# A change to a kernel

A Trainium2 kernel in raw Bass for eight cores. Each change is traced through the code before it is run; then its result is given, and at the end why.

## The inputs

From the reference program:

~~~python
kernel_name = 'mk_seq_postln_d1_jaxref_1024_b21275'
def setup_inputs(seed: int = 0):
    np.random.seed(seed)
    _w = jnp.asarray
    def _L0_attn_setup():
        import jax, jax.numpy as jnp
        import numpy as np
        B, S, D, K = (4, 4096, 1024, 64)
        key = jax.random.key(seed)
        kx, kq, kk, kv, ko = jax.random.split(key, 5)
        scale = 1.0 / np.sqrt(D)
        return {'x': jax.random.normal(kx, (B, S, D), dtype=jnp.float32), 'Wq': jax.random.uniform(kq, (K, D), dtype=jnp.float32, minval=-scale, maxval=scale), 'Wk': jax.random.uniform(kk, (K, D), dtype=jnp.float32, minval=-scale, maxval=scale), 'Wv': jax.random.uniform(kv, (K, D), dtype=jnp.float32, minval=-scale, maxval=scale), 'Wo': jax.random.uniform(ko, (D, K), dtype=jnp.float32, minval=-1.0 / np.sqrt(K), maxval=1.0 / np.sqrt(K))}
    _L0_attn_in = _L0_attn_setup()
    def _L0_ffn_setup():
        import jax, jax.numpy as jnp
        import numpy as np
        B, S, H, E, K, F = (4, 2048, 1024, 8, 512, 4096)
        key = jax.random.key(seed)
        k0, k1, k2, k3 = jax.random.split(key, 4)
        sc = lambda d: 1.0 / np.sqrt(d).astype(np.float32)
        return {'x': jax.random.normal(k0, (B, S, H), jnp.float32), 'Wg': jax.random.normal(k1, (E, H), jnp.float32) * sc(H), 'W1': jax.random.normal(k2, (E, H, F), jnp.float32) * sc(H), 'b1': jnp.zeros((E, F), jnp.float32), 'W2': jax.random.normal(k3, (E, F, H), jnp.float32) * sc(F), 'b2': jnp.zeros((E, H), jnp.float32)}
    _L0_ffn_in = _L0_ffn_setup()
    _d = {
        "L0_attn_x": _L0_attn_in["x"],
        "L0_attn_Wq": _L0_attn_in["Wq"],
        "L0_attn_Wk": _L0_attn_in["Wk"],
        "L0_attn_Wv": _L0_attn_in["Wv"],
        "L0_attn_Wo": _L0_attn_in["Wo"],
        "L0_ffn_Wg": _L0_ffn_in["Wg"],
        "L0_ffn_W1": _L0_ffn_in["W1"],
        "L0_ffn_b1": _L0_ffn_in["b1"],
        "L0_ffn_W2": _L0_ffn_in["W2"],
        "L0_ffn_b2": _L0_ffn_in["b2"],
    }
    _x0 = _d["L0_attn_x"]
    _d["L0_attn_x"] = jax.random.normal(jax.random.fold_in(jax.random.key(seed), 1), (8, 2048, 1024), dtype=_x0.dtype)
    del _x0
    return _d
~~~

## The kernel

This version passes the check below. Parts that the changes do not touch are left out, as marked.

~~~python
import numpy as np
import ml_dtypes
import concourse.bass as bass
import concourse.mybir as mybir
from concourse.bass_utils import run_bass_kernel_spmd
from contextlib import ExitStack
F32 = mybir.dt.float32
BF16 = mybir.dt.bfloat16
I32 = mybir.dt.int32
AF = mybir.ActivationFunctionType
ALU = mybir.AluOpType
IOA = bass.IndirectOffsetOnAxis
AX = mybir.AxisListType.X
S = 2048
D = 1024
HT = 8
E = 8
F = 4096
FT = 32
QD = 64
KSEL = 512
NCH = S // 128
NG = 4
NS = KSEL // 128
EPS = 1e-5
ROUNDS = 10
RING = 14
NPC = 16
T_FFN = FT + 2 * (3 + NS)
V_FFN = 2 * NS
S_ORDER = [[0, 1, 2, 3], [2, 3, 0, 1]]
AM_OFF = [0, 512, 896, 1152]
EARLY = 6
def piece_done(gi):
    e, k = divmod(gi, NPC)
    if k < 8:
        return e * T_FFN + 4 * (k + 1)
    hh, q = divmod(k - 8, 4)
    base = e * T_FFN + FT + hh * (3 + NS)
    return base + (q + 1 if q < 3 else 3 + NS)
def out_done(e, hh, i):
    return e * T_FFN + FT + hh * (3 + NS) + 3 + i + 1
def build_program():
    nc = bass.Bass("TRN2", target_bir_lowering=False)
    def din(name, shape, dt=F32):
        return nc.dram_tensor(name, shape, dt, kind="ExternalInput").ap()
# ... lines 47 to 59 left out
    out_d = nc.dram_tensor("out", [S, D], F32, kind="ExternalOutput").ap()
    x1acc = nc.dram_tensor("x1acc", [S, D], F32, kind="Internal").ap()
    x1bf = nc.dram_tensor("x1bf", [S, D], BF16, kind="Internal").ap()
    with ExitStack() as st_:
        def sb(name, shape, dt=F32):
            return st_.enter_context(nc.sbuf_tensor(name, shape, dt))
        def sem(name):
            return st_.enter_context(nc.semaphore(name))
# ... lines 68 to 71 left out
        outsb = sb("outsb", [128, NS, D], F32)
        pick_a = sb("pick_a", [128, NCH, 128], BF16)
        def h1T(k_):
            return big0[:, k_ * KSEL:(k_ + 1) * KSEL]
# ... lines 76 to 79 left out
        def two_slots(i):
            return ring[:, i:i + 2, :].rearrange("p s f -> p (s f)").bitcast(F32)
        xn = [outsb[:]] + [two_slots(i).rearrange("p (c d) -> p c d", d=D)
                           for i in (8, 10, 12)]
        x2 = ring[:, 0:8, :].rearrange("p s f -> p (s f)").bitcast(F32).rearrange(
# ... lines 85 to 114 left out
        kbias = sb("kbias", [1, 128], BF16)
        ones_b = sb("ones_b", [1, 128], BF16)
        deneps = sb("deneps", [128, NCH])
        rden = sb("rden", [128, NCH])
# ... lines 119 to 153 left out
        gsum = sb("gsum", [128, NS])
        G2 = [sb(f"G{i}", [128, NS]) for i in range(2)]
        idx2 = [sb(f"idx{i}", [128, NS], I32) for i in range(2)]
        b1f = sb("b1f", [128, E, FT])
        b2bf2 = [sb(f"b2bf{i}", [1, D], BF16) for i in range(2)]
        cb = sb("cb_s", [128, 1060], BF16)
        cf = sb("cf_s", [128, 138])
# ... lines 161 to 164 left out
        before = cb[:, 768:896]
# ... lines 166 to 169 left out
        C_EPS = cf[:, 136:137]
        C_NEG = cf[0:QD, 137:138]
# ... lines 172 to 176 left out
        bank = [st_.enter_context(nc.psum_tensor(f"bank{i}", [128, 512], F32))
# ... lines 178 to 182 left out
        ps_ex = [bank[5][:].bitcast(BF16), bank[6][:].bitcast(BF16)]
        PS4 = [bank[2], bank[3], bank[0], bank[1]]
        s_wkvq = sem("s_wkvq")
        s_xT = [sem(f"s_xT{g}") for g in range(NG)]
        s_xn = [sem(f"s_xn{g}") for g in range(NG)]
        s_cst = sem("s_cst")
        s_wsm = sem("s_wsm")
# ... lines 190 to 212 left out
        s_numb = sem("s_numb")
        s_st = sem("s_st")
        s_kvs = sem("s_kvs")
        s_gd = sem("s_gd")
        s_lgx = sem("s_lgx")
        s_del = sem("s_del")
        s_x1p = sem("s_x1p")
        s_sq = sem("s_sq")
        s_var = sem("s_var")
        s_ln = sem("s_ln")
        s_rstd = sem("s_rstd")
        s_nmr = sem("s_nmr")
        s_lgm = sem("s_lgm")
        s_esm = sem("s_esm")
        s_sm = sem("s_sm")
        s_norm = sem("s_norm")
        s_x1b = sem("s_x1b")
        s_x1st = sem("s_x1st")
        s_probT = sem("s_probT")
        s_cnt = sem("s_cnt")
        s_sum = sem("s_sum")
        s_tot = sem("s_tot")
        s_base = sem("s_base")
        s_slot = sem("s_slot")
        s_slotT = sem("s_slotT")
        s_pick = sem("s_pick")
        s_disp = sem("s_disp")
        s_idx = sem("s_idx")
        s_gat = sem("s_gat")
        s_ext = sem("s_ext")
        s_exe = sem("s_exe")
        s_wld = [sem(f"s_wld{i}") for i in range(RING)]
        s_b2p = [sem("s_b2a"), sem("s_b2b")]
        s_tffn = sem("s_tffn")
        s_vffn = sem("s_vffn")
        s_affn = sem("s_affn")
        s_gsc = sem("s_gsc")
        s_x2ld = [sem(f"s_x2ld{i}") for i in range(NCH)]
        s_var2 = sem("s_var2")
        s_ln2 = sem("s_ln2")
        s_rstd2 = sem("s_rstd2")
        s_shift2 = sem("s_shift2")
        s_norm2 = sem("s_norm2")
        s_ost = sem("s_ost")
        s_vself = sem("s_vself")
        block = st_.enter_context(nc.Block())
        @block.sync
        def _(sync):
            def load_xT(g):
                if g >= 2:
                    sync.wait_ge(s_gx, g - 1)
                sync.dma_start(out=xTf[g % 2].rearrange("p k t -> p (k t)"),
                               in_=xT_d[g]).then_inc(s_xT[g], 16)
            def load_xn(g):
                sync.dma_start(
                    out=xn[g],
                    in_=x_d[512 * g:512 * (g + 1), :].rearrange("(c p) d -> p c d", p=128),
                ).then_inc(s_xn[g], 16)
            sync.dma_start(out=wkvq_f, in_=wkvq_d).then_inc(s_wkvq, 16)
            load_xT(0)
            load_xT(1)
            load_xn(0)
            load_xT(2)
            load_xn(1)
            load_xT(3)
            load_xn(2)
            load_xn(3)
            for g in range(NG):
                sync.wait_ge(s_norm, 4 * (g + 1))
                sync.dma_start(
                    out=x1acc[512 * g:512 * (g + 1), :].rearrange("(c p) d -> p c d", p=128),
                    in_=xn[g]).then_inc(s_x1st, 16)
            sync.wait_ge(s_gsc, 16 * NS * E)
            for c in range(NCH):
                sync.dma_start(out=x2[:, c, :],
                               in_=x1acc[128 * c:128 * (c + 1), :]).then_inc(s_x2ld[c], 16)
            for c in range(NCH):
                sync.wait_ge(s_norm2, c + 1)
                sync.dma_start(out=out_d[128 * c:128 * (c + 1), :],
                               in_=x2[:, c, :]).then_inc(s_ost, 16)
            sync.wait_ge(s_ost, 16 * NCH)
        @block.gpsimd
        def _(gpsimd):
            def wload(gi):
                e, k = divmod(gi, NPC)
                if gi >= RING:
                    gpsimd.wait_ge(s_tffn, piece_done(gi - RING))
                src = w1_d[e, k] if k < 8 else w2_d[e, (k - 8) // 4, (k - 8) % 4]
                gpsimd.dma_start(out=ring[:, gi % RING, :],
                                 in_=src).then_inc(s_wld[gi % RING], 16)
            def gathers(e):
                gpsimd.wait_ge(s_idx, e + 1)
                if e > 0:
                    gpsimd.wait_ge(s_ext, NS * e)
                for sN in range(NS):
                    gpsimd.indirect_dma_start(
                        exg[:, sN, :], None,
                        x1bf, IOA(idx2[e % 2][:, sN:sN + 1], 0),
                    ).then_inc(s_gat, 16)
            def b2load(e):
                if e >= 2:
                    gpsimd.wait_ge(s_tffn, out_done(e - 2, 1, NS - 1))
                gpsimd.dma_start(out=b2bf2[e % 2][:],
                                 in_=b2_d[e:e + 1, :]).then_inc(s_b2p[e % 2], 16)
            def scatter_adds(e):
                if e > 0:
                    gpsimd.wait_ge(s_gsc, 16 * NS * e)
                gpsimd.wait_ge(s_vffn, e * V_FFN + V_FFN)
                for sN in range(NS):
                    gpsimd.indirect_dma_start(
                        x1acc, IOA(idx2[e % 2][:, sN:sN + 1], 0),
                        outsb[:, sN, :], None,
                        compute_op=ALU.add,
                    ).then_inc(s_gsc, 16)
            gpsimd.wait_ge(s_woT, 16)
            gpsimd.tensor_copy(woT_b, woT_f).then_inc(s_woTb, 1)
            b2load(0)
            b2load(1)
            for g in range(NG):
                gpsimd.wait_ge(s_nmr, g + 1)
                for c in range(4 * g, 4 * g + 4):
                    gpsimd.tensor_scalar(xn[g][:, c % 4, :], xn[g][:, c % 4, :],
                                         rstd1[:, c:c + 1], nmr1[:, c:c + 1],
                                         ALU.mult, ALU.add).then_inc(s_norm, 1)
                gpsimd.wait_ge(s_norm, 4 * (g + 1))
                gpsimd.dma_start(
                    out=x1bf[512 * g:512 * (g + 1), :].rearrange("(c p) d -> p c d", p=128),
                    in_=xn[g]).then_inc(s_x1b, 16)
                if g == 1:
                    gpsimd.wait_ge(s_xn[3], 16)
                if g >= 1:
                    wload(2 * g - 2)
                    wload(2 * g - 1)
            gpsimd.wait_ge(s_x1b, 16 * NG)
            gathers(0)
            wload(6)
            wload(7)
            gpsimd.wait_ge(s_x1st, 16 * NG)
            for gi in range(8, RING):
                wload(gi)
            for gi in range(RING, E * NPC):
                e, k = divmod(gi - RING, NPC)
                wload(gi)
                if k == 0 and e > 0:
                    scatter_adds(e - 1)
                if k == 3 and e + 1 < E:
                    gathers(e + 1)
                if k == 12 and e + 2 < E:
                    b2load(e + 2)
            scatter_adds(E - 1)
        @block.tensor
        def _(tensor):
            def t_kvq(g):
                xb = xTb[g % 2]
                tensor.wait_ge(s_xTb, g + 1)
                if g > 0:
                    tensor.wait_ge(s_feat, 2 * g - 1)
                    tensor.wait_ge(s_vb, g)
                tensor.matmul(bank[0][:], kbias[:], one_row[:], start=True, stop=False)
                for kt in range(HT):
                    mm = tensor.matmul(bank[0][:], wkvq_b[:, kt, 0:128], xb[:, kt, :],
                                       start=False, stop=(kt == HT - 1))
                mm.then_inc(s_kv, 1)
                if g > 0:
                    tensor.wait_ge(s_feat, 2 * g)
                tensor.matmul(bank[1][0:QD, :], ones_b[0:1, 0:QD], one_row[:],
                              start=True, stop=False)
                for kt in range(HT):
                    mm = tensor.matmul(bank[1][0:QD, :], wkvq_b[:, kt, 128:192], xb[:, kt, :],
                                       start=False, stop=(kt == HT - 1))
                mm.then_inc(s_q, 1)
            def t_gate(g):
                if g > 0:
                    tensor.wait_ge(s_part, g)
                for kt in range(HT):
                    r = 32 * (kt % 4)
                    mm = tensor.matmul(bank[2][r:r + 32, :], wg_c[:, kt, :],
                                       xTf[g % 2][:, kt, :],
                                       start=(kt < 4), stop=(kt >= 4))
                mm.then_inc(s_gx, 1)
            tensor.wait_ge(s_init, 1)
            tensor.wait_ge(s_wb, 1)
            t_kvq(0)
            tensor.wait_ge(s_wgs, 1)
            tensor.matmul(bank[7][:, 0:32], mean_w, wg_s[:],
                          start=True, stop=True).then_inc(s_wgm, 1)
            tensor.wait_ge(s_wgc, 1)
            for kt in range(HT):
                mm = tensor.matmul(bank[7][0:QD, 64:72], woN_f[:, kt, :], wg_c[:, kt, 0:E],
                                   start=(kt == 0), stop=(kt == HT - 1))
            mm.then_inc(s_gw, 1)
            t_gate(0)
            for g in range(NG):
                tensor.wait_ge(s_feat, 2 * g + 2)
                tensor.wait_ge(s_vb, g + 1)
                if g > 0:
                    tensor.wait_ge(s_lgx, g)
                else:
                    tensor.wait_ge(s_gwe, 1)
                    tensor.wait_ge(s_cst, 48)
                for c in range(4):
                    mm = tensor.transpose(kvt_ps[:, 128 * c:128 * (c + 1)],
                                          KVb[:, 128 * c:128 * (c + 1)], identb)
                mm.then_inc(s_kvt, 1)
                if g > 0:
                    tensor.wait_ge(s_x1p, 4 * g - 1)
                for j in range(4):
# ... lines 420 to 422 left out
                    tensor.matmul(bank[3 + j % 2][:, 0:n], KVb[0:QD, 128 * j:128 * (j + 1)],
                                  Qb[g % 2][:, 128 * j:512],
                                  start=True, stop=True).then_inc(s_am, 1)
                if g + 1 < NG:
                    t_kvq(g + 1)
                    t_gate(g + 1)
                if g > 0:
                    tensor.wait_ge(s_x1p, 4 * g)
                    tensor.wait_ge(s_kvs, g)
                    tensor.matmul(bank[5][0:QD + 1, :], kv_b[:], Qb[g % 2],
                                  start=True, stop=False)
                tensor.wait_ge(s_kvts, g + 1)
                tensor.wait_ge(s_amb, 4 * g + 4)
                for j in range(4):
                    n = 128 * (4 - j)
                    mm = tensor.matmul(bank[5][0:QD + 1, 128 * j:512], kvt[:, j, 64:129],
                                       amb[:, AM_OFF[j]:AM_OFF[j] + n],
                                       start=(g == 0 and j == 0), stop=(j == 3))
                mm.then_inc(s_num, 1)
                for c in range(4):
                    mm = tensor.matmul(bank[7][0:QD, 0:QD + 1], kvt[:, c, 0:QD],
                                       kvt[:, c, 64:129], start=(c == 0), stop=(c == 3))
                mm.then_inc(s_st, 1)
                tensor.wait_ge(s_kvs, g + 1)
                tensor.wait_ge(s_numf, g + 1)
                tensor.wait_ge(s_part, g + 1)
                for c in range(4):
                    tensor.matmul(gd_ps[:, c, :], num_f[:, 128 * c:128 * (c + 1)], gw_e[:],
                                  start=True, stop=True)
                    mm = tensor.matmul(xg_ps[:, c, :], part[g % 2][:, 128 * c:128 * (c + 1)],
                                       sel32, start=True, stop=True)
                mm.then_inc(s_gd, 1)
                tensor.wait_ge(s_numb, g + 1)
                if g == 0:
                    tensor.wait_ge(s_woTb, 1)
                for c in range(4):
                    if c >= 2:
                        tensor.wait_ge(s_x1p, 4 * g + c - 1)
                    b = 3 if c % 2 == 0 else 5
                    tensor.matmul(bank[b][:], num_b[:, 128 * c:128 * (c + 1)],
                                  woT_b[:, 0:512], start=True, stop=True)
                    tensor.matmul(bank[b + 1][:], num_b[:, 128 * c:128 * (c + 1)],
                                  woT_b[:, 512:1024], start=True, stop=True).then_inc(s_del, 1)
            tensor.wait_ge(s_sm, NG)
            tensor.transpose(bank[2][:, 0:128], sm_sb[:].rearrange("p c e -> p (c e)"),
                             identf).then_inc(s_probT, 1)
            for r in range(ROUNDS):
                tensor.wait_ge(s_cnt, r + 1)
                tensor.matmul(bank[3][:, 0:8], same, cnt[:],
                              start=True, stop=True).then_inc(s_sum, 1)
            tensor.wait_ge(s_tot, 1)
            tensor.matmul(bank[3][:, 0:2], before, tot[:], start=True, stop=True)
            tensor.matmul(bank[3][:, 2:4], same, tot[:],
                          start=True, stop=True).then_inc(s_base, 1)
            tensor.wait_ge(s_slot, 1)
            tensor.transpose(bank[2][:, 0:128], slot_t, identf).then_inc(s_slotT, 1)
            def t_dispatch(e):
                tensor.wait_ge(s_pick, e + 1)
                for c in range(NCH):
                    mm = tensor.matmul(ps_gd, pick_a[:, c, :],
                                       pay[:, c, :, :].rearrange("p s v -> p (s v)"),
                                       start=(c == 0), stop=(c == NCH - 1))
                mm.then_inc(s_disp, 1)
            def t_exT(e, sN):
                if sN == 0:
                    tensor.wait_ge(s_gat, 16 * NS * (e + 1))
                if NS * e + sN >= 2:
                    tensor.wait_ge(s_exe, NS * e + sN - 1)
                for kt in range(HT):
                    mm = tensor.transpose(ps_ex[sN % 2][:, 128 * kt:128 * (kt + 1)],
                                          exg[:, sN, 128 * kt:128 * (kt + 1)], identb)
                mm.then_inc(s_ext, 1)
            t_dispatch(0)
            for sN in range(NS):
                t_exT(0, sN)
            for e in range(E):
                AB = e * FT
                VB = e * V_FFN
                tensor.wait_ge(s_exe, NS * (e + 1))
                for g8 in range(8):
                    if g8 == 2 and e + 1 < E:
                        t_dispatch(e + 1)
                    gi = e * NPC + g8
                    tensor.wait_ge(s_wld[gi % RING], 16 * (gi // RING + 1))
                    for jj in range(4):
                        kk = g8 * 4 + jj
                        if AB + kk - 1 > 0:
                            tensor.wait_ge(s_affn, AB + kk - 1)
                        if kk < 2 and e > 0:
                            tensor.wait_ge(s_vffn, VB - 4 + kk + 1)
                        for kt in range(HT):
                            mm = tensor.matmul(bank[kk % 2][:],
                                               slot[gi % RING][:, kt, 128 * jj:128 * (jj + 1)],
                                               exT2[e % 2][:, kt * KSEL:(kt + 1) * KSEL],
                                               start=(kt == 0), stop=(kt == HT - 1))
                        mm.then_inc(s_tffn, 1)
                tensor.wait_ge(s_b2p[e % 2], 16 * (e // 2 + 1))
                if e > 0:
                    tensor.wait_ge(s_vffn, VB)
                for hh in range(2):
                    for q in range(4):
                        gi = e * NPC + 8 + 4 * hh + q
                        tensor.wait_ge(s_wld[gi % RING], 16 * (gi // RING + 1))
                        if hh == 0:
                            tensor.wait_ge(s_affn, AB + 8 * (q + 1))
                        for i in range(NS):
                            sN = S_ORDER[hh][i] if q == 3 else i
                            if hh == 0 and q == 0 and sN == 2:
                                tensor.wait_ge(s_affn, AB + FT)
                            if hh == 1 and q == 0:
                                tensor.wait_ge(s_vffn, VB + sN + 1)
                            for f in range(8):
                                mm = tensor.matmul(PS4[sN][:],
                                                   h1T(8 * q + f)[:, 128 * sN:128 * (sN + 1)],
                                                   slot[gi % RING][:, f, :],
                                                   start=(q == 0 and f == 0), stop=False)
                            if q == 3:
                                mm = tensor.matmul(PS4[sN][:], ones_b[:],
                                                   b2bf2[e % 2][0:1, 512 * hh:512 * (hh + 1)],
                                                   start=False, stop=True)
                                mm.then_inc(s_tffn, 1)
                        if q < 3:
                            mm.then_inc(s_tffn, 1)
                        if hh == 1 and e + 1 < E:
                            t_exT(e + 1, q)
        @block.vector
        def _(vector):
            vcnt = [0]
            def vg(ins):
                ins.then_inc(s_vself, 1)
                vcnt[0] += 1
                vector.wait_ge(s_vself, vcnt[0])
            def cast_xT(g):
                vector.wait_ge(s_xT[g], 16)
                if g >= 2:
                    vector.wait_ge(s_q, g - 1)
                vector.tensor_copy(xTb[g % 2], xTf[g % 2]).then_inc(s_xTb, 1)
            def feats(g):
                vector.wait_ge(s_exp, 2 * g + 1)
                if g > 0:
                    vector.wait_ge(s_am, 4 * g)
                vector.scalar_tensor_tensor(KVb[0:QD, :], exp_k, 1.0, bank[0][0:QD, :],
                                            ALU.min, ALU.max).then_inc(s_feat, 1)
                vector.wait_ge(s_exp, 2 * g + 2)
                vector.scalar_tensor_tensor(Qb[g % 2], exp_q, 1.0, bank[1][0:QD, :],
                                            ALU.min, ALU.max).then_inc(s_feat, 1)
            def stats_a(g):
                cs = slice(4 * g, 4 * g + 4)
                vg(vector.tensor_tensor(mean1[:, cs], sums[:, cs, 0], sums[:, cs, 1], ALU.add))
                vg(vector.tensor_scalar_mul(mean1[:, cs], mean1[:, cs], 1.0 / D))
                vg(vector.tensor_tensor(msq1[:, cs], mean1[:, cs], mean1[:, cs], ALU.mult))
                vector.wait_ge(s_sq, 4 * g + 4)
                vector.scalar_tensor_tensor(var1[:, cs], ssq[:, cs], 1.0 / D, msq1[:, cs],
                                            ALU.mult, ALU.subtract).then_inc(s_var, 1)
            def stats_b(g):
                cs = slice(4 * g, 4 * g + 4)
                vector.wait_ge(s_rstd, g + 1)
                vector.scalar_tensor_tensor(nmr1[:, cs], mean1[:, cs], -1.0, rstd1[:, cs],
                                            ALU.mult, ALU.mult).then_inc(s_nmr, 1)
                vg(vector.tensor_tensor(
                    lg[:, cs, :], lgx[:, cs, :],
                    rstd1[:, cs].unsqueeze(2).broadcast_to((128, 4, E)), ALU.mult))
                vg(vector.reduce_max(lmax[:, cs].unsqueeze(2), lg[:, cs, :], AX))
                vector.tensor_tensor(
# ... lines 587 to 589 left out
            def stats_c(g):
                cs = slice(4 * g, 4 * g + 4)
                vector.wait_ge(s_esm, g + 1)
                vg(vector.reduce_sum(esum[:, cs].unsqueeze(2), e_sb[:, cs, :], AX))
                vg(vector.reciprocal(erec[:, cs], esum[:, cs]))
                vector.tensor_tensor(
                    sm_sb[:, cs, :], e_sb[:, cs, :],
                    erec[:, cs].unsqueeze(2).broadcast_to((128, 4, E)),
                    ALU.mult).then_inc(s_sm, 1)
            vector.memset(one_row[:], 1.0)
            vector.memset(ones_b[:], 1.0)
            vector.memset(kbias[:, 0:QD], 1.0)
            vector.memset(kbias[:, QD:128], 0.0)
# ... lines 603 to 625 left out
            vector.wait_ge(s_cst, 48)
            for g in range(NG):
                cs = slice(4 * g, 4 * g + 4)
                for j in range(4):
                    n = 128 * (4 - j)
                    vector.wait_ge(s_am, 4 * g + j + 1)
                    vector.tensor_tensor(amb[:, AM_OFF[j]:AM_OFF[j] + n],
                                         bank[3 + j % 2][:, 0:n], cmask[:, 0:n],
                                         ALU.mult).then_inc(s_amb, 1)
                if g > 0:
                    stats_b(g - 1)
                if g + 1 < NG:
                    feats(g + 1)
                vector.wait_ge(s_numf, g + 1)
                vector.tensor_copy(num_b, num_f[0:QD, :]).then_inc(s_numb, 1)
                vector.wait_ge(s_st, g + 1)
                vg(vector.tensor_tensor(state_f[:], state_f[:], bank[7][0:QD, 0:QD + 1],
                                        ALU.add))
                vector.tensor_copy(kv_b[:], state_f[:]).then_inc(s_kvs, 1)
                vector.wait_ge(s_gd, g + 1)
                vg(vector.tensor_scalar_add(deneps[:, cs].unsqueeze(2), gd_ps[:, :, 8:9], 1e-6))
                vg(vector.reciprocal(rden[:, cs], deneps[:, cs]))
                vg(vector.tensor_tensor(
                    gdr[:, cs, :], gd_ps[:, :, 0:E],
                    rden[:, cs].unsqueeze(2).broadcast_to((128, 4, E)), ALU.mult))
                vector.tensor_tensor(lgx[:, cs, :], gdr[:, cs, :], xg_ps,
                                     ALU.add).then_inc(s_lgx, 1)
                vector.wait_ge(s_xn[g], 16)
                for c in range(4):
                    cc = 4 * g + c
                    b = 3 if c % 2 == 0 else 5
                    vector.wait_ge(s_del, cc + 1)
                    vector.scalar_tensor_tensor(
                        xn[g][:, c, 0:512], bank[b][:], rden[:, cc:cc + 1],
                        xn[g][:, c, 0:512], ALU.mult, ALU.add,
                        accum_out=sums[:, cc, 0:1])
                    vector.scalar_tensor_tensor(
                        xn[g][:, c, 512:1024], bank[b + 1][:], rden[:, cc:cc + 1],
                        xn[g][:, c, 512:1024], ALU.mult, ALU.add,
                        accum_out=sums[:, cc, 1:2]).then_inc(s_x1p, 1)
                if g + 2 < NG:
                    cast_xT(g + 2)
                if g > 0:
                    stats_c(g - 1)
                vector.wait_ge(s_x1p, 4 * g + 4)
                stats_a(g)
            stats_b(NG - 1)
            stats_c(NG - 1)
            vector.wait_ge(s_sm, NG)
            vg(vector.tensor_copy(gsplit[:, :, :, 0], sm_sb[:]))
            vg(vector.tensor_tensor(gres, sm_sb[:], gsplit[:, :, :, 0], ALU.subtract))
            vector.wait_ge(s_probT, 1)
            vg(vector.tensor_copy(prob, bank[2][:, 0:128]))
            for r in range(ROUNDS):
                vg(vector.tensor_tensor(cand[:], thr[:].bitcast(I32).broadcast_to((128, 8)),
                                        step_s[:, r, :], ALU.bitwise_or))
                with nc.allow_low_precision(reason="counts up to 128 are exact in bf16"):
                    for k in range(1, 8):
                        ins = vector.tensor_scalar(ge[:, k - 1, :], prob,
                                                   cand[:, k:k + 1].bitcast(F32), None,
                                                   ALU.is_ge, ALU.add,
                                                   accum_out=cnt[:, k:k + 1])
                ins.then_inc(s_cnt, 1)
                vector.wait_ge(s_sum, r + 1)
                vg(vector.scalar_tensor_tensor(kept[:], bank[3][:, 0:8], float(KSEL),
                                               cand[:].bitcast(F32),
                                               ALU.is_ge, ALU.mult))
                vg(vector.reduce_max(thr[:], kept[:], AX))
            with nc.allow_low_precision(reason="counts up to 128 are exact in bf16"):
                vector.tensor_scalar(gt, prob, thr[:], None, ALU.is_gt, ALU.add,
                                     accum_out=tot[:, 0:1])
                vector.tensor_scalar(eq, prob, thr[:], None, ALU.is_equal, ALU.add,
                                     accum_out=tot[:, 1:2]).then_inc(s_tot, 1)
            vector.wait_ge(s_tot, 1)
            vector.tensor_tensor_scan(gt_run, gt, zero[:], 0.0, ALU.add, ALU.add)
            vg(vector.tensor_tensor_scan(eq_run, eq, zero[:], 0.0, ALU.add, ALU.add))
            vector.wait_ge(s_base, 1)
            vg(vector.tensor_copy(base[:], bank[3][:, 0:4]))
            vector.tensor_scalar_add(base[:, 0:1], base[:, 0:1], -4097.0)
            vg(vector.scalar_tensor_tensor(base[:, 1:2], base[:, 1:2], -4097.0,
                                           base[:, 2:3], ALU.add, ALU.add))
            vector.scalar_tensor_tensor(gt, gt_run, base[:, 0:1], gt,
                                        ALU.add, ALU.mult)
            vg(vector.scalar_tensor_tensor(eq, eq_run, base[:, 1:2], eq,
                                           ALU.add, ALU.mult))
            vector.scalar_tensor_tensor(slot_t, gt, 4096.0, eq,
                                        ALU.add, ALU.add).then_inc(s_slot, 1)
            vg(vector.tensor_copy(gsplit[:, :, :, 1], gres))
            vg(vector.tensor_tensor(gsplit[:, :, :, 2], gres, gsplit[:, :, :, 1],
# ... lines 715 to 723 left out
            def picks(e):
                if e > 0:
                    vector.wait_ge(s_disp, e)
                vector.tensor_tensor(
                    pick_a[:],
                    slot_a[:, :, e].unsqueeze(2).broadcast_to((128, NCH, 128)),
                    iota_s[:, 0:128].unsqueeze(1).broadcast_to((128, NCH, 128)),
                    ALU.is_equal)
                vg(vector.tensor_tensor(
                    pick_b[:],
                    slot_b[:, :, e].unsqueeze(2).broadcast_to((128, NCH, NS)),
                    iota_s[:, 128:128 + NS].unsqueeze(1).broadcast_to((128, NCH, NS)),
                    ALU.is_equal))
                vector.tensor_tensor(
                    pay[:, :, :, 0:2],
                    pick_b[:].unsqueeze(3).broadcast_to((128, NCH, NS, 2)),
                    ids_sb.unsqueeze(2).broadcast_to((128, NCH, NS, 2)),
                    ALU.mult)
                vector.tensor_tensor(
                    pay[:, :, :, 2:5],
                    pick_b[:].unsqueeze(3).broadcast_to((128, NCH, NS, 3)),
                    gsplit[:, :, e, :].unsqueeze(2).broadcast_to((128, NCH, NS, 3)),
                    ALU.mult).then_inc(s_pick, 1)
            def slots_of(e):
                if e >= 2:
                    vector.wait_ge(s_gsc, 16 * NS * (e - 1))
                vector.wait_ge(s_disp, e + 1)
                vg(vector.tensor_copy(dg[:].rearrange("p s v -> p (s v)"), ps_gd))
                vector.scalar_tensor_tensor(idx2[e % 2][:], dg[:, :, 1], 128.0,
                                            dg[:, :, 0], ALU.mult,
                                            ALU.add).then_inc(s_idx, 1)
                vg(vector.tensor_tensor(gsum[:], dg[:, :, 2], dg[:, :, 3], ALU.add))
                vg(vector.tensor_tensor(G2[e % 2][:], gsum[:], dg[:, :, 4], ALU.add))
            picks(0)
            slots_of(0)
            for e in range(E):
                if e + 1 < E:
                    picks(e + 1)
                    slots_of(e + 1)
                for hh in range(2):
                    for i in range(NS):
                        sN = S_ORDER[hh][i]
                        if hh == 0 and i == 0 and e > 0:
                            vector.wait_ge(s_gsc, 16 * NS * e)
                        vector.wait_ge(s_tffn, out_done(e, hh, i))
                        vector.tensor_scalar(outsb[:, sN, 512 * hh:512 * (hh + 1)],
                                             PS4[sN][:], G2[e % 2][:, sN:sN + 1],
                                             None, ALU.mult).then_inc(s_vffn, 1)
            def stats2(c):
                vector.wait_ge(s_x2ld[c], 16)
                vector.bn_stats(half_st[:, c, 0:6], x2[:, c, 0:512])
                vg(vector.bn_stats(half_st[:, c, 6:12], x2[:, c, 512:1024]))
                vector.bn_aggr(mv[:, c, :], half_st[:, c, :]).then_inc(s_var2, 1)
            stats2(0)
            for c in range(NCH):
                if c + 1 < NCH:
                    stats2(c + 1)
                vector.wait_ge(s_rstd2, c + 1)
                vector.scalar_tensor_tensor(shift2[:, c:c + 1], mv[:, c, 0:1], -1.0,
                                            rstd2[:, c:c + 1], ALU.mult,
                                            ALU.mult).then_inc(s_shift2, 1)
        @block.scalar
        def _(scalar):
            scalar.dma_start(out=wg_f.rearrange("p k e -> p (k e)"),
                             in_=wg_d).then_inc(s_wsm, 16)
            scalar.dma_start(out=cf[:], in_=cf_d).then_inc(s_cst, 16)
            scalar.dma_start(out=woN_f.rearrange("p k m -> p (k m)"),
                             in_=woN_d).then_inc(s_wsm, 16)
            scalar.dma_start(out=cb[:], in_=cb_d).then_inc(s_cst, 16)
            scalar.dma_start(out=woT_f, in_=woT_d).then_inc(s_woT, 16)
            scalar.dma_start(out=step_s[:].rearrange("p r k -> p (r k)"),
                             in_=step_d).then_inc(s_cst, 16)
            scalar.dma_start(out=b1f[:].rearrange("p e f -> p (e f)"),
                             in_=b1_d).then_inc(s_wsm, 16)
            def exps(g):
                scalar.wait_ge(s_kv, g + 1)
                if g > 0:
                    scalar.wait_ge(s_feat, 2 * g)
                scalar.activation(exp_k, bank[0][0:QD, :], AF.Exp,
                                  bias=C_NEG).then_inc(s_exp, 1)
                if g > 0:
# ... lines 805 to 810 left out
            def parts(g):
                scalar.wait_ge(s_gx, g + 1)
                if g >= 2:
                    scalar.wait_ge(s_gd, g - 1)
                scalar.activation(part[g % 2], bank[2][:], AF.Copy).then_inc(s_part, 1)
            def e_soft(g):
                cs = slice(4 * g, 4 * g + 4)
                scalar.wait_ge(s_lgm, g + 1)
                scalar.activation(e_sb[:, cs, :], lg[:, cs, :], AF.Exp).then_inc(s_esm, 1)
            scalar.wait_ge(s_cst, 48)
            exps(0)
            parts(0)
            for g in range(NG):
                cs = slice(4 * g, 4 * g + 4)
                scalar.wait_ge(s_kvt, g + 1)
                if g > 0:
                    scalar.wait_ge(s_st, g)
                scalar.activation(kvt[:, :, 0:128],
                                  kvt_ps.rearrange("p (c m) -> p c m", c=4),
                                  AF.Copy).then_inc(s_kvts, 1)
                if g + 1 < NG:
                    exps(g + 1)
                scalar.wait_ge(s_num, g + 1)
                scalar.activation(num_f, bank[5][0:QD + 1, :], AF.Copy).then_inc(s_numf, 1)
                if g + 1 < NG:
                    parts(g + 1)
                if g > 0:
# ... lines 838 to 849 left out
                scalar.activation(rstd1[:, cs], ln1[:, cs], AF.Exp,
                                  scale=-0.5).then_inc(s_rstd, 1)
            e_soft(NG - 1)
            def a_exT(e):
                for sN in range(NS):
                    scalar.wait_ge(s_ext, NS * e + sN + 1)
                    scalar.activation(
                        exT2[e % 2][:].rearrange("p (k s) -> p k s", k=HT)[
                            :, :, 128 * sN:128 * (sN + 1)],
                        ps_ex[sN % 2].rearrange("p (k s) -> p k s", k=HT),
                        AF.Copy).then_inc(s_exe, 1)
            a_exT(0)
            scalar.wait_ge(s_wsm, 48)
            for e in range(E):
                for kk in range(FT):
                    scalar.wait_ge(s_tffn, e * T_FFN + kk + 1)
                    scalar.activation(h1T(kk), bank[kk % 2][:], AF.Gelu_apprx_tanh,
                                      bias=b1f[:, e, kk:kk + 1]).then_inc(s_affn, 1)
                if e + 1 < E:
                    a_exT(e + 1)
            def rstd_of(c):
                scalar.wait_ge(s_var2, c + 1)
                scalar.activation(lnv[:, c:c + 1], mv[:, c, 1:2], AF.Ln,
                                  bias=C_EPS).then_inc(s_ln2, 1)
                scalar.wait_ge(s_ln2, c + 1)
                scalar.activation(rstd2[:, c:c + 1], lnv[:, c:c + 1], AF.Exp,
                                  scale=-0.5).then_inc(s_rstd2, 1)
# ... lines 877 to 885 left out
def _consts():
    i = np.arange(128)
    bf = ml_dtypes.bfloat16
    triu = (i[:, None] <= i[None, :]).astype(np.float32)
    cmask = np.concatenate([triu, np.ones((128, 384), np.float32)], axis=1)
    same = i[:, None] % E == i[None, :] % E
    before = same & (i[:, None] // E < i[None, :] // E)
    t = i[:, None] + 128 * np.arange(NCH)[None, :]
    ids = np.stack([t % 128, t // 128], axis=-1).reshape(128, NCH * 2)
    iota = np.tile(np.concatenate([i, np.arange(NS)])[None, :], (128, 1))
    cb = np.concatenate([np.eye(128), cmask, same, before, ids, iota], axis=1).astype(bf)
    sel32 = (i[:, None] % 32 == np.arange(E)[None, :]).astype(np.float32)
    cf = np.concatenate([np.eye(128), sel32, np.full((128, 1), EPS), np.full((128, 1), -1.0)],
                        axis=1).astype(np.float32)
    step = np.arange(8)[None, :] << (27 - 3 * np.arange(ROUNDS))[:, None]
    step = np.tile(step.reshape(1, 8 * ROUNDS), (128, 1)).astype(np.int32)
    return dict(cb=cb, cf=cf, step=step)
def _rows_by_tile(w):
    n, m = w.shape
    return np.ascontiguousarray(
        w.reshape(n // 128, 128, m).transpose(1, 0, 2)).reshape(128, -1)
def _w1_tiles(w1):
    w = np.asarray(w1).reshape(E, 8, 128, 8, 512)
    return np.ascontiguousarray(w.transpose(0, 3, 2, 1, 4)).reshape(E, 8, 128, 4096)
def _w2_tiles(w2):
    w = np.asarray(w2).reshape(E, 4, 8, 128, 2, 512)
    return np.ascontiguousarray(w.transpose(0, 4, 1, 3, 2, 5)).reshape(E, 2, 4, 128, 4096)
def kernel(L0_attn_x, L0_attn_Wq, L0_attn_Wk, L0_attn_Wv, L0_attn_Wo,
           L0_ffn_Wg, L0_ffn_W1, L0_ffn_b1, L0_ffn_W2, L0_ffn_b2):
    x = np.asarray(L0_attn_x)
    B = x.shape[0]
# ... lines 917 to 940 left out
~~~

## The check

Each version is built for the chip and then run in the instruction-level simulator with its race detector on. The run must end, and the outputs must be finite and agree with the reference within bounds. A version can fail by a data race, a semaphore race, a deadlock, NaN or inf, wrong values, a read of memory that it has not written, or a refusal by the build. The simulator fills memory that was never written with NaN and refuses most reads of bytes that still belong to an earlier tile.

## Change 1, to the kernel above

~~~diff
--- before.py
+++ after.py
@@ -243,6 +243,8 @@
         s_exe = sem("s_exe")
         s_wld = [sem(f"s_wld{i}") for i in range(RING)]
         s_b2p = [sem("s_b2a"), sem("s_b2b")]
+        s_b2m = sem("s_b2m")
+        s_b2v = sem("s_b2v")
         s_tffn = sem("s_tffn")
         s_vffn = sem("s_vffn")
         s_affn = sem("s_affn")
@@ -311,7 +313,7 @@
                     ).then_inc(s_gat, 16)
             def b2load(e):
                 if e >= 2:
-                    gpsimd.wait_ge(s_tffn, out_done(e - 2, 1, NS - 1))
+                    gpsimd.wait_ge(s_b2m, 2 * (e - 1))
                 gpsimd.dma_start(out=b2bf2[e % 2][:],
                                  in_=b2_d[e:e + 1, :]).then_inc(s_b2p[e % 2], 16)
             def scatter_adds(e):
@@ -492,6 +494,14 @@
                     mm = tensor.transpose(ps_ex[sN % 2][:, 128 * kt:128 * (kt + 1)],
                                           exg[:, sN, 128 * kt:128 * (kt + 1)], identb)
                 mm.then_inc(s_ext, 1)
+            def t_b2(e, hh):
+                tensor.wait_ge(s_b2p[e % 2], 16 * (e // 2 + 1))
+                if hh == 0:
+                    tensor.wait_ge(s_idx, min(e + 2, E))
+                else:
+                    tensor.wait_ge(s_b2v, 2 * e + 1)
+                tensor.matmul(bank[4][:], ones_b[:], b2bf2[e % 2][0:1, 512 * hh:512 * (hh + 1)],
+                              start=True, stop=True).then_inc(s_b2m, 1)
             t_dispatch(0)
             for sN in range(NS):
                 t_exT(0, sN)
@@ -502,6 +512,8 @@
                 for g8 in range(8):
                     if g8 == 2 and e + 1 < E:
                         t_dispatch(e + 1)
+                    if g8 == 4 or g8 == 6:
+                        t_b2(e, g8 // 2 - 2)
                     gi = e * NPC + g8
                     tensor.wait_ge(s_wld[gi % RING], 16 * (gi // RING + 1))
                     for jj in range(4):
@@ -516,7 +528,6 @@
                                                exT2[e % 2][:, kt * KSEL:(kt + 1) * KSEL],
                                                start=(kt == 0), stop=(kt == HT - 1))
                         mm.then_inc(s_tffn, 1)
-                tensor.wait_ge(s_b2p[e % 2], 16 * (e // 2 + 1))
                 if e > 0:
                     tensor.wait_ge(s_vffn, VB)
                 for hh in range(2):
@@ -535,16 +546,16 @@
                                 mm = tensor.matmul(PS4[sN][:],
                                                    h1T(8 * q + f)[:, 128 * sN:128 * (sN + 1)],
                                                    slot[gi % RING][:, f, :],
-                                                   start=(q == 0 and f == 0), stop=False)
+                                                   start=(q == 0 and f == 0),
+                                                   stop=(q == 3 and f == 7))
                             if q == 3:
-                                mm = tensor.matmul(PS4[sN][:], ones_b[:],
-                                                   b2bf2[e % 2][0:1, 512 * hh:512 * (hh + 1)],
-                                                   start=False, stop=True)
                                 mm.then_inc(s_tffn, 1)
                         if q < 3:
                             mm.then_inc(s_tffn, 1)
-                        if hh == 1 and e + 1 < E:
-                            t_exT(e + 1, q)
+                        if e + 1 < E and hh == 0 and q == 3:
+                            t_exT(e + 1, 0)
+                        if e + 1 < E and hh == 1 and q < 3:
+                            t_exT(e + 1, q + 1)
         @block.vector
         def _(vector):
             vcnt = [0]
@@ -760,15 +771,26 @@
                 if e + 1 < E:
                     picks(e + 1)
                     slots_of(e + 1)
+                if e > 0:
+                    vector.wait_ge(s_gsc, 16 * NS * e)
+                else:
+                    vector.wait_ge(s_x1st, 16 * NG)
                 for hh in range(2):
+                    vector.wait_ge(s_b2m, 2 * e + hh + 1)
+                    for sN in range(NS):
+                        ins = vector.tensor_scalar(outsb[:, sN, 512 * hh:512 * (hh + 1)],
+                                                   bank[4][:], G2[e % 2][:, sN:sN + 1],
+                                                   None, ALU.mult)
+                    ins.then_inc(s_b2v, 1)
+                for hh in range(2):
+                    vector.wait_ge(s_b2v, 2 * e + hh + 1)
                     for i in range(NS):
                         sN = S_ORDER[hh][i]
-                        if hh == 0 and i == 0 and e > 0:
-                            vector.wait_ge(s_gsc, 16 * NS * e)
+                        hs = slice(512 * hh, 512 * (hh + 1))
                         vector.wait_ge(s_tffn, out_done(e, hh, i))
-                        vector.tensor_scalar(outsb[:, sN, 512 * hh:512 * (hh + 1)],
-                                             PS4[sN][:], G2[e % 2][:, sN:sN + 1],
-                                             None, ALU.mult).then_inc(s_vffn, 1)
+                        vector.scalar_tensor_tensor(outsb[:, sN, hs], PS4[sN][:],
+                                                    G2[e % 2][:, sN:sN + 1], outsb[:, sN, hs],
+                                                    ALU.mult, ALU.add).then_inc(s_vffn, 1)
             def stats2(c):
                 vector.wait_ge(s_x2ld[c], 16)
                 vector.bn_stats(half_st[:, c, 0:6], x2[:, c, 0:512])
~~~

### Trace

1. Hunks, in order.
 - Adds semaphores `s_b2m` (tensor, bias matmul) and `s_b2v` (vector, bias product).
 - `b2load`: the guard changes from `s_tffn` to `s_b2m >= 2*(e-1)`; buffer `b2bf2[e % 2]`.
 - New `t_b2(e, hh)`: waits on `s_b2p`, then `s_idx` or `s_b2v`; writes `bank[4]`.
 - `t_b2` is called at `g8` 4 and 6.
 - The old `s_b2p` wait before the second layer is removed.
 - The bias matmul leaves the `PS4` groups; `stop` moves to `q == 3 and f == 7`.
 - `t_exT(e+1, ·)` moves one place earlier.
 - Vector: new waits, eight `tensor_scalar` writes of `outsb` from `bank[4]`, and evictions that become multiply-add onto `outsb`.

2. Semaphores. Each new one has a single incrementing engine. `s_b2m` gains 2 per expert, ending at 16; `s_b2v` likewise. The budget is the 256 semaphores on the core, of which some are reserved. The printed names with their lists come to fewer, though some declarations are left out; two more is small growth.

3. `b2load`. For e=2 it needs `s_b2m >= 2`, which means `t_b2(0,0)` and `t_b2(0,1)` have completed: exactly the readers of `b2bf2[0]`. For e=7 it needs 12, which `t_b2(5,1)` gives (2*5+2). Does the gpsimd queue block there? `b2load(e+2)` follows `wload` at k=12, which waits on `piece_done(16e+12)`, a second-layer count later than `g8 == 6` of expert e. The count is therefore already met. On `s_b2p`, load e+2 is issued only after `t_b2(e,·)` passed its wait for the earlier load, so increments of two loads cannot mix.

4. `t_b2` and `bank[4]`. The operands are `ones_b[:]` [1,128] and a [1,512] bf16 row, giving [128,512] fp32, one full bank, with `start` and `stop` both set. Every row receives b2. The definition of `ps_gd` is left out, so its bank is unknown; taking the worst case, `bank[4]`, the order is checked.
 - e=0: `t_dispatch(1)` at `g8 == 2`; `slots_of(1)` copies `ps_gd` with `vg`, then raises `s_idx` to 2. `t_b2(0,0)` waits for `min(2, 8)` = 2, after that copy. Attention-phase reads of `bank[4]` are earlier on the vector queue.
 - `t_b2(e,1)` waits for `s_b2v >= 2e+1`, raised by the last of four reads of the hh=0 result. VectorE is strict FIFO, as the TensorE page says, and the evictions use this count as a completion too.
 - `t_dispatch(2)` in e=1 overwrites the bank: are the hh=1 reads of e=0 finished? At kk=0 tensor waits for `s_vffn >= VB - 4 + 1` = 5, an eviction issued after `vector.wait_ge(s_b2v, 2)`. The reads are finished.
 - e=7 has no dispatch, and `s_idx >= 8` was met during e=6. That wait alone would not order `t_b2(7,0)` after the e=6 bias reads. The kk=0 wait, `s_vffn >= 53`, does: eviction 53 sits behind `s_b2v >= 14`.

5. Does `t_b2(e,0)` close a cycle? Middle trip, e=3. `s_idx >= 5` needs `slots_of(4)`, hence `s_gsc >= 192` and `s_disp >= 5`. The dispatch is at `g8 == 2`, already passed. `s_gsc` 192 needs `scatter_adds(2)`, issued after `wload(14+48)`, which waits on `piece_done(48)` = 3*T_FFN+4, met by group 0. It also needs `s_vffn >= 24`, the evictions of e=2, whose matmuls are past. Then vector waits for `s_gsc` 192 and `s_b2m >= 7`, which `t_b2(3,0)` supplies at `g8 == 4`. The weights of groups 4 to 7 were queued an expert earlier. At e=7, `s_gsc >= 448` comes from `scatter_adds(6)` at gi=126, inside the range. For e=0, `s_x1st >= 64` depends only on the sync queue's stores. No cycle appears.

6. Counts of `s_tffn`. Per half, q=0..2 give one each and q=3 gives four, on the last f matmul. That is 3+NS as before; `t_b2` does not touch `s_tffn`. `out_done` and `piece_done` still name the right events. The eviction reads `PS4[sN]` after its f=7 matmul, the last of its group.

7. `t_exT` move. `(e+1,0)` now runs after hh=0, q=3. Gathers for e+1 sit after `wload(14+16e+3)`, guarded by first-layer group 3, and need `s_idx >= e+2` and `s_ext >= 4(e+1)`, both earlier. Bank 5: its guard is `s_exe >= 4(e+1)-1`, the scalar copy of slot 2 of expert e. `(e+1,2)` at hh=1, q=1 needs `s_exe >= 4e+5`; scalar produces it after the FT activations, which depend only on first-layer matmuls. The last, slot 3, is at q=2; all four calls are made. `exT2[(e+1)%2]` was last read by expert e-1, whose matmuls precede.

8. `outsb` before the first write. `outsb` is also `xn[0]`, read by two DMAs: the `x1acc` store and the `x1bf` store. The first is closed by `vector.wait_ge(s_x1st, 16 * NG)`. Is the second left open? `gathers(0)` follows `gpsimd.wait_ge(s_x1b, 16 * NG)`, tensor's `t_exT(0,0)` waits for `s_gat`, and `t_b2(0,0)` is later on that queue; vector waits for its `s_b2m`. The chain orders it. For e>0, `s_gsc >= 64e` now stands ahead of both halves' bias writes, so the scatter's reads are over.

9. Read-modify-write on vector. The VectorE page warns that back-to-back instructions do not make a read-after-write safe. Here `vector.wait_ge(s_b2v, 2 * e + hh + 1)` precedes each half's evictions. All (sN, hh) blocks were written by the bias loops. The arithmetic is `PS4*G2 + b2*G2`, equal to the former `(PS4+b2)*G2`. `G2[e%2]` was finished with `vg` in `slots_of(e)`, and `slots_of(e+1)` writes the other copy. Operands: one PSUM tensor, a [128,1] scalar, an SBUF fp32 tensor starting at partition 0; legal, and at most one PSUM tensor input.

10. Consumers. `scatter_adds(e)` waits for `s_vffn >= 8(e+1)`, covering all multiply-adds. hh=1 matmuls wait for `VB + sN + 1`, matching `S_ORDER[0]`; the next expert's banks 0 and 1 match `S_ORDER[1]` starting with 2, 3.

11. Weighing. No step left an unordered pair, a cycle or a wrong count. The riskiest access is the reuse of `bank[4]` between dispatch payload and bias; `s_idx` at `min(e + 2, E)`, `s_b2v`, and the kk=0 `s_vffn` wait close it. Residual doubt is what the left-out lines place in that bank. The forecast is a pass.

Verdict before the run: it passes the check (chance of passing: 90 in 100).

### Result

The version passed the check. It also gave the right result on a Trainium2 chip.

## Why change 1 passed

A near version failed with a data race:

~~~text
RaceCondition: Single-core race (core 0)
WRITE(outsb) without proper synchronization with prior op READ(outsb) that updates s_x1st to 16, but this WRITE only waited on s_x1st >= 0. The prior op is SDMA packets on HWDGE queue of SP (qSPDynamicHW) engines 0,1,2,3,4,5,6,7,8,9,10,11,12,13,14,15 (#9 on engine 0).
Prior Instruction I-58 :  SP DMACopy out=[dt.float32@x1acc_set:[[1024, 128], [131072, 4], [1, 1024]]] in=[dt.float32@outsb_set:[[4096, 128], [1024, 4], [1, 1024]]] queue=qSPDynamicHW mode=Copy oob_is_err=True cce_op=AluOpType.bypass single_packet=False ant_dge_precooked=True  update:S[s_x1st]+=16
[cut]
~~~

From that version to this one:

~~~diff
--- before.py
+++ after.py
@@ -774,4 +774,6 @@
                 if e > 0:
                     vector.wait_ge(s_gsc, 16 * NS * e)
+                else:
+                    vector.wait_ge(s_x1st, 16 * NG)
                 for hh in range(2):
                     vector.wait_ge(s_b2m, 2 * e + hh + 1)
~~~

`outsb` is also `xn[0]`: `xn = [outsb[:]] + ...`. The sync queue stores `xn[0]` to `x1acc` and raises `s_x1st`. The change makes vector write `outsb` much earlier, in the bias loop, whose only own wait before its first write in expert 0 of the near version is on `s_b2m`. For expert 0 there is no `s_gsc` to wait on, so the store's read could still be in flight.

The line that keeps it right is `vector.wait_ge(s_x1st, 16 * NG)`, in the `else` arm. The two versions differ only in that arm. Without it the detector names this pair: the DMACopy from `outsb` to `x1acc`, updating `s_x1st` to 16, against a write of `outsb` that "only waited on s_x1st >= 0". The message does not print the writing instruction; likely it is the first bias `tensor_scalar`.

Before the change, the first write of `outsb` in expert 0 came after `s_tffn >= out_done(0, 0, 0)`. Those matmuls used ring pieces 8 and up, which gpsimd loads after `gpsimd.wait_ge(s_x1st, 16 * NG)`. The bias matmuls use no ring piece and are now issued at `g8` 4 and 6, before tensor waits for pieces 8 and up, so they escape that chain. The rule comes from the message and the code: a DMA's read is over for another engine once a wait chain covers its semaphore, not merely because the DMA was issued earlier.

The trace in hindsight. The forecast was right. Step 8 decided it: it found that `outsb` is `xn[0]`, named `vector.wait_ge(s_x1st, 16 * NG)` for the `x1acc` store, and closed the `x1bf` store through `s_x1b`, `gathers(0)`, `s_gat` and `s_b2m`. Step 11 nevertheless ranked `bank[4]` as the riskiest access; the near version shows that the `outsb` wait is needed, while no version printed here tests the `bank[4]` waits.

Recounted: `s_idx` 2 for expert 0, `s_vffn` 5 and 53, `s_b2v` 14, `s_gsc` 192 and 448, `s_b2m` 7 and 12 all hold. 

Step 4 assumed the worst for the left-out definition of `ps_gd`. The pass in the simulator, and the right result on the chip, settle the doubt about left-out lines in that bank.

To carry over. When a write to a buffer that shares storage with an earlier DMA's source moves ahead of the data it used to wait for, check the first trip separately: find which wait, direct or through another queue, covered that DMA's semaphore, and whether the moved write still has it.
